# A change to a kernel

A Trainium2 kernel in Tile for eight cores. Each change is traced through the code before it is run; then its result is given, and at the end why.

## The inputs

From the reference program:

~~~python
kernel_name = 'mk_flamingo_gated_d1_seqx_r4_bbd7c3'
~~~

The reference program's inputs, by name, type and shape, before any split over the cores:

~~~text
x: bfloat16 [8, 256, 256]
ctx_1024: bfloat16 [8, 120, 256]
g_xattn: bfloat16 [1]
g_ffn: bfloat16 [1]
L0_xattn_Wq: bfloat16 [256, 256]
L0_xattn_bq: bfloat16 [256]
L0_xattn_Wk: bfloat16 [256, 256]
L0_xattn_bk: bfloat16 [256]
L0_xattn_Wv: bfloat16 [256, 256]
L0_xattn_bv: bfloat16 [256]
L0_ffn_router_w: bfloat16 [8, 256]
L0_ffn_gate_w: bfloat16 [8, 704, 256]
L0_ffn_up_w: bfloat16 [8, 704, 256]
L0_ffn_down_w: bfloat16 [8, 256, 704]
~~~

## The kernel

This version passes the check below.

~~~python
import concourse.bass as bass
import concourse.tile as tile
from concourse import mybir
from concourse.libnrt import PhysicalAddress, get_dma_mask_from_physical, logical_to_physical_core_id
BF = mybir.dt.bfloat16
F16 = mybir.dt.float16
F32 = mybir.dt.float32
ALU = mybir.AluOpType
ACT = mybir.ActivationFunctionType
AX = mybir.AxisListType
G = [list(range(8))]
CORES = ("core_a", "core_b", "hbm")
NTOK, H, KV, I, E, A = 256, 256, 120, 704, 8, 14
CAP = 4 * A
NS = E * CAP
RJ = E * A
BIG = 4096.0
def input_shard_spec():
    return {
        "x": (CORES, None, None),
        "ctx_1024": (CORES, None, None),
        "L0_ffn_gate_w": (CORES, None, None),
        "L0_ffn_up_w": (CORES, None, None),
        "L0_ffn_down_w": (CORES, None, None),
    }
def kernel(tc: tile.TileContext, ins: dict, outs: list) -> None:
    nc = tc.nc
    pe, act, dve, pool, sp = nc.tensor, nc.scalar, nc.vector, nc.gpsimd, nc.sync
    out = outs[0]
    ET = mybir.EngineType
    order = {ET.PE, ET.Activation, ET.DVE, ET.Pool, ET.SP}
    with (
        tc.sbuf_pool(name="sb", bufs=1) as sb,
        tc.psum_pool(name="ps", bufs=1) as ps,
    ):
        def st(shape, dt, name):
            return sb.tile(shape, dt, name=name)
        def pf(name):
            return ps.tile([128, 512], F32, name=name, tag="mm", bufs=6)
        def pb(name):
            return ps.tile([128, 1024], BF, name=name, tag="mm", bufs=6)
        disp = st([128, E, 2 * CAP], BF, "disp")
        yret = st([RJ, 4, H], BF, "yret")
        gath = st([128, 2, 8, H], BF, "gath")
        idb = st([128, 128], BF, "idb")
        idf = st([128, 128], F32, "idf")
        oneb = st([128, 128], BF, "oneb")
        warm = st([128, 512], BF, "warm")
        epsb = st([128, 1], F32, "epsb")
        pool.memset(idb[:], 0.0)
        pool.affine_select(out=idb[:], in_=idb[:], pattern=[[1, 128]], compare_op=ALU.not_equal, fill=1.0, base=0, channel_multiplier=-1)
        with (
            tc.collective(replica_groups=G, shared_outs=[disp[:], yret[:], gath[:]], sems=5) as cc,
            tc.manual_schedule(engines=order),
        ):
            act.preload_act_table_set("natural_log_exp_and_others")
            xs = st([128, 2, H], BF, "xs")
            cx = st([KV, H], BF, "cx")
            wq = st([128, 2, H], BF, "wq")
            wk = st([128, 2, H], BF, "wk")
            wv = st([128, 2, H], BF, "wv")
            wg = st([128, 5, H], BF, "wg")
            wu = st([128, 5, H], BF, "wu")
            wt = st([128, H], BF, "wt")
            wd = st([128, 2, I], BF, "wd")
            bq = st([1, H], BF, "bq")
            bk = st([1, H], BF, "bk")
            bv = st([1, H], BF, "bv")
            wr = st([E, H], BF, "wr")
            gg = st([128, 2], BF, "gg")
            two = lambda t: t.rearrange("(t p) f -> p t f", p=128)
            sp.dma_start(out=cx[:], in_=ins["ctx_1024"][0])
            act.dma_start(out=wk[:], in_=two(ins["L0_xattn_Wk"][:]))
            sp.dma_start(out=xs[:], in_=two(ins["x"][0]))
            act.dma_start(out=wq[:], in_=two(ins["L0_xattn_Wq"][:]))
            sp.dma_start(out=bk[:], in_=ins["L0_xattn_bk"][:].unsqueeze(0))
            sp.dma_start(out=bq[:], in_=ins["L0_xattn_bq"][:].unsqueeze(0))
            sp.dma_start(out=wv[:], in_=two(ins["L0_xattn_Wv"][:]))
            sp.dma_start(out=bv[:], in_=ins["L0_xattn_bv"][:].unsqueeze(0))
            sp.dma_start(out=wg[:], in_=ins["L0_ffn_gate_w"][0, 0:640, :].rearrange("(t p) f -> p t f", p=128))
            sp.dma_start(out=wu[:], in_=ins["L0_ffn_up_w"][0, 0:640, :].rearrange("(t p) f -> p t f", p=128))
            sp.dma_start(out=wt[0:64, :], in_=ins["L0_ffn_up_w"][0, 640:704, :])
            sp.dma_start(out=wt[64:128, :], in_=ins["L0_ffn_gate_w"][0, 640:704, :])
            sp.dma_start(out=wd[:], in_=two(ins["L0_ffn_down_w"][0]))
            dve.memset(warm[:], 0.0)
            dve.memset(oneb[:], 1.0)
            dve.memset(idf[:], 0.0)
            dve.memset(epsb[:], 1e-5)
            a = st([128, 6, NS], BF, "a")
            dT = st([128, 6, H], BF, "dT")
            dve.memset(a[64:128, 5, :], 0.0)
            dve.memset(dT[64:128, 5, :], 0.0)
            tri = st([128, 128], BF, "tri")
            base_row = st([1, E], BF, "base_row")
            ttab = st([128, NS], F16, "ttab")
            pool.affine_select(out=idf[:], in_=idf[:], pattern=[[1, 128]], compare_op=ALU.not_equal, fill=1.0, base=0, channel_multiplier=-1)
            pool.dma_start(out=gg[:, 0:1], in_=ins["g_xattn"][:].unsqueeze(0).to_broadcast([128, 1]))
            pool.dma_start(out=gg[:, 1:2], in_=ins["g_ffn"][:].unsqueeze(0).to_broadcast([128, 1]))
            pool.dma_start(out=wr[:], in_=ins["L0_ffn_router_w"][:])
            pool.affine_select(out=tri[:], in_=oneb[:], pattern=[[1, 128]], compare_op=ALU.is_ge, fill=0.0, base=0, channel_multiplier=-1)
            pool.affine_select(out=tri[:], in_=tri[:], pattern=[[1, 128]], compare_op=ALU.not_equal, fill=-BIG, base=0, channel_multiplier=-1)
            pool.iota(base_row[:], pattern=[[256, E]], base=int(BIG), channel_multiplier=0, allow_small_or_imprecise_dtypes=True)
            tg = st([128, 2], F32, "tg")
            pool.tensor_scalar(tg[:], gg[:], 20.0, -20.0, ALU.min, ALU.max)
            pool.iota(ttab[:].rearrange("p (j e a) -> p j e a", j=4, e=E), pattern=[[A, 4], [256, E], [1, A]], base=0, channel_multiplier=0, allow_small_or_imprecise_dtypes=True)
            warm_p = pf("warm_p")
            for i in range(5):
                pe.matmul(warm_p[:], lhsT=warm[:, 0:128], rhs=warm[:], start=True, stop=True)
            s6 = st([128, 2, 6], F32, "s6")
            mv1 = st([128, 2, 2], F32, "mv1")
            msd = st([128, 2, 2], F32, "msd")
            lnv = st([128, 2], F32, "lnv")
            rr = st([128, 2], F32, "rr")
            cT_p = pb("cT_p")
            for ht in range(2):
                pe.transpose(cT_p[:, ht * 128: ht * 128 + KV], cx[:, ht * 128:(ht + 1) * 128], idb[0:KV, 0:KV])
            cT = st([128, 2, 128], BF, "cT")
            xT = st([128, 2, 256], BF, "xT")
            dve.tensor_copy(cT[:, :, 0:KV], cT_p[:, 0:256].rearrange("p (a b) -> p a b", a=2)[:, :, 0:KV])
            for ht in range(2):
                xT_p = pb("xT_p")
                for t in range(2):
                    pe.transpose(xT_p[:, t * 128:(t + 1) * 128], xs[:, t, ht * 128:(ht + 1) * 128], idb[:])
                act.copy(xT[:, ht, :], xT_p[:, 0:256])
            for t in range(2):
                dve.bn_stats(out=s6[:, t, :], in_=xs[:, t, :])
            for t in range(2):
                dve.bn_aggr(out=mv1[:, t, :], in_=s6[:, t, :])
            act.activation(lnv[:], mv1[:, :, 1], ACT.Ln, bias=epsb[:], scale=1.0)
            act.activation(msd[:, :, 1], lnv[:], ACT.Exp, scale=0.5)
            act.activation(rr[:], lnv[:], ACT.Exp, scale=-0.5)
            dve.tensor_scalar(msd[:, :, 0], mv1[:, :, 0], -1.0, None, ALU.mult)
            KT_p = pf("KT_p")
            for dt in range(2):
                o = KT_p[:, dt * 128: dt * 128 + KV]
                for ht in range(2):
                    pe.matmul(o, lhsT=wk[:, ht, dt * 128:(dt + 1) * 128], rhs=cT[:, ht, 0:KV], start=(ht == 0), stop=False)
                pe.matmul(o, lhsT=bk[0:1, dt * 128:(dt + 1) * 128], rhs=oneb[0:1, 0:KV], start=False, stop=True)
            KT = st([128, 2, 128], BF, "KT")
            dve.tensor_copy(KT[:, :, 0:KV], KT_p[:, 0:256].rearrange("p (a b) -> p a b", a=2)[:, :, 0:KV])
            QT = st([128, 2, 256], BF, "QT")
            for dt in range(2):
                QT_p = pf("QT_p")
                for ht in range(2):
                    pe.matmul(QT_p[:, 0:256], lhsT=wq[:, ht, dt * 128:(dt + 1) * 128], rhs=xT[:, ht, :], start=(ht == 0), stop=(ht == 1))
                (dve.tensor_copy if dt else act.copy)(QT[:, dt, :], QT_p[:, 0:256])
            cs_p = pf("cs_p")
            for dt in range(2):
                d = slice(dt * 128, (dt + 1) * 128)
                for ht in range(2):
                    pe.matmul(cs_p[:, 2 * dt:2 * dt + 1], lhsT=wq[:, ht, d], rhs=oneb[:, 0:1], start=(ht == 0), stop=(ht == 1))
                pe.matmul(cs_p[:, 2 * dt + 1:2 * dt + 2], lhsT=bq[0:1, d], rhs=oneb[0:1, 0:1], start=True, stop=True)
            cb = st([128, 2, 2], BF, "cb")
            dve.tensor_copy(cb[:].rearrange("p a b -> p (a b)"), cs_p[:, 0:4])
            sc_p = pf("sc_p")
            for dt in range(2):
                pe.matmul(sc_p[0:2, 0:KV], lhsT=cb[:, dt, :], rhs=KT[:, dt, 0:KV], start=(dt == 0), stop=(dt == 1))
            scr = st([2, 128], F32, "scr")
            dve.tensor_copy(scr[:, 0:KV], sc_p[0:2, 0:KV])
            ms_p = pf("ms_p")
            for t in range(2):
                pe.transpose(ms_p[0:2, t * 128:(t + 1) * 128], msd[:, t, :], idf[:])
            msr = st([2, 256], F32, "msr")
            act.copy(msr[:], ms_p[0:2, 0:256])
            S_p = [pf("S_p%d" % t) for t in range(2)]
            for t in range(2):
                for dt in range(2):
                    pe.matmul(S_p[t][:, 0:KV], lhsT=QT[:, dt, t * 128:(t + 1) * 128], rhs=KT[:, dt, 0:KV], start=(dt == 0), stop=False)
            for t in range(2):
                pe.matmul(S_p[t][:, 0:KV], lhsT=msr[:, t * 128:(t + 1) * 128], rhs=scr[:, 0:KV], start=False, stop=True)
            act.activation(tg[:], tg[:], ACT.Exp, scale=2.0)
            pool.tensor_scalar(tg[:], tg[:], 1.0, None, ALU.add)
            tgb = st([128, 2], F32, "tgb")
            wsum = st([E, 1], F32, "wsum")
            wrc = st([E, H], BF, "wrc")
            wrT = st([128, 2, E], BF, "wrT")
            mx = st([128, 2], F32, "mx")
            nm = st([128, 2], F32, "nm")
            Pu = st([128, 2, 128], BF, "Pu")
            sm = st([128, 2], F32, "sm")
            rs = st([128, 2], F32, "rs")
            Pn = st([128, 2, 128], BF, "Pn")
            for t in range(2):
                dve.tensor_reduce(out=mx[:, t:t + 1], in_=S_p[t][:, 0:KV], axis=AX.X, op=ALU.max, negate=True)
                dve.tensor_mul(nm[:, t:t + 1], mx[:, t:t + 1], rr[:, t:t + 1])
                act.activation(Pu[:, t, 0:KV], S_p[t][:, 0:KV], ACT.Exp, bias=nm[:, t:t + 1], scale=rr[:, t:t + 1], accum_out=sm[:, t:t + 1])
            dve.reciprocal(tg[:], tg[:])
            dve.tensor_scalar(tgb[:], tg[:], -2.0, 1.0, ALU.mult, ALU.add)
            dve.tensor_scalar(tgb[:, 0:1], tgb[:, 0:1], 1.0 / 16.0, None, ALU.mult)
            dve.tensor_reduce(out=wsum[:], in_=wr[:], axis=AX.X, op=ALU.add)
            pool.tensor_scalar(wsum[:], wsum[:], 1.0 / H, None, ALU.mult)
            pool.tensor_scalar(wrc[:], wr[:], wsum[:], None, ALU.subtract)
            V_p = pf("V_p")
            for ht in range(2):
                pe.matmul(V_p[0:KV, 0:H], lhsT=cT[:, ht, 0:KV], rhs=wv[:, ht, :], start=(ht == 0), stop=False)
            pe.matmul(V_p[0:KV, 0:H], lhsT=oneb[0:1, 0:KV], rhs=bv[:], start=False, stop=True)
            V = st([KV, H], BF, "V")
            VT_p = pf("VT_p")
            for dt in range(2):
                o = VT_p[:, dt * 128: dt * 128 + KV]
                for ht in range(2):
                    pe.matmul(o, lhsT=wv[:, ht, dt * 128:(dt + 1) * 128], rhs=cT[:, ht, 0:KV], start=(ht == 0), stop=False)
                pe.matmul(o, lhsT=bv[0:1, dt * 128:(dt + 1) * 128], rhs=oneb[0:1, 0:KV], start=False, stop=True)
            VT = st([128, 2, 128], BF, "VT")
            act.activation(V[:], V_p[0:KV, 0:H], ACT.Identity, scale=tgb[0:KV, 0:1])
            act.copy(VT[:, :, 0:KV], VT_p[:, 0:256].rearrange("p (a b) -> p a b", a=2)[:, :, 0:KV])
            wrT_p = pb("wrT_p")
            for ht in range(2):
                pe.transpose(wrT_p[:, ht * E:(ht + 1) * E], wrc[:, ht * 128:(ht + 1) * 128], idb[0:E, 0:E])
            act.copy(wrT[:].rearrange("p a b -> p (a b)"), wrT_p[:, 0:2 * E])
            for t in range(2):
                dve.reciprocal(rs[:, t:t + 1], sm[:, t:t + 1])
                dve.tensor_scalar(Pn[:, t, 0:KV], Pu[:, t, 0:KV], rs[:, t:t + 1], None, ALU.mult)
            VW_p = pf("VW_p")
            for dt in range(2):
                pe.matmul(VW_p[0:KV, 0:E], lhsT=VT[:, dt, 0:KV], rhs=wrT[:, dt, :], start=(dt == 0), stop=(dt == 1))
            VW = st([KV, E], BF, "VW")
            act.activation(VW[:], VW_p[0:KV, 0:E], ACT.Identity, scale=tgb[0:KV, 0:1])
            x1_p = [ps.tile([128, 512], F32, name="x1_p%d" % t, tag="x1", bufs=2) for t in range(2)]
            for t in range(2):
                pe.matmul(x1_p[t][:, 0:H], lhsT=idb[:], rhs=xs[:, t, :], start=True, stop=False, skip_group_check=True)
            gT = st([128, 2, 640], BF, "gT")
            uT = st([128, 2, 640], BF, "uT")
            tT = st([128, 2, 128], BF, "tT")
            def w_transposes(w, kt):
                w_p = pb("w_p")
                for it in range(5):
                    pe.transpose(w_p[:, it * 128:(it + 1) * 128], w[:, it, kt * 128:(kt + 1) * 128], idb[:])
                return w_p
            lc_p = pf("lc_p")
            lg3 = lc_p[:, 0:2 * E].rearrange("p (t e) -> p t e", t=2)
            cd3 = lc_p[:, 2 * E:4 * E].rearrange("p (t e) -> p t e", t=2)
            first = True
            for t in range(2):
                for ht in range(2):
                    pe.matmul(lg3[:, t, :], lhsT=xT[:, ht, t * 128:(t + 1) * 128], rhs=wrT[:, ht, :], start=first, stop=False, skip_group_check=True)
                    first = False
                pe.matmul(cd3[:, t, :], lhsT=oneb[0:1, :], rhs=base_row[:], start=False, stop=False, skip_group_check=True)
            PT = st([KV, 2, 128], BF, "PT")
            gp0 = w_transposes(wg, 0)
            for t in range(2):
                PT_p = pb("PT_p")
                pe.transpose(PT_p[0:KV, 0:128], Pn[:, t, 0:KV], idb[:])
                dve.tensor_copy(PT[:, t, :], PT_p[0:KV, 0:128])
            act.copy(gT[:, 0, :], gp0[:, 0:640])
            gp1 = w_transposes(wg, 1)
            for t in range(2):
                pe.matmul(lg3[:, t, :], lhsT=PT[:, t, :], rhs=VW[:], start=False, stop=True, skip_group_check=True)
                pe.matmul(x1_p[t][:, 0:H], lhsT=PT[:, t, :], rhs=V[:], start=False, stop=False, skip_group_check=True)
            act.copy(gT[:, 1, :], gp1[:, 0:640])
            s62 = st([128, 2, 6], F32, "s62")
            mv2 = st([128, 2, 2], F32, "mv2")
            nm2 = st([128, 2], F32, "nm2")
            lnv2 = st([128, 2], F32, "lnv2")
            r2 = st([128, 2], F32, "r2")
            lmax = st([128, 2], F32, "lmax")
            oh = st([128, 2, E], BF, "oh")
            slot = st([128, 2], F32, "slot")
            x1c = st([128, 2, H], BF, "x1c")
            dve.tensor_reduce(out=lmax[:], in_=lg3, axis=AX.X, op=ALU.max)
            dve.tensor_tensor(out=oh[:], in0=lg3, in1=lmax[:].unsqueeze(2).to_broadcast([128, 2, E]), op=ALU.is_equal)
            pe.matmul(cd3[:, 0, :], lhsT=tri[:], rhs=oh[:, 0, :], start=False, stop=True, skip_group_check=True)
            pe.matmul(cd3[:, 1, :], lhsT=oneb[:], rhs=oh[:, 0, :], start=False, stop=False, skip_group_check=True)
            pe.matmul(cd3[:, 1, :], lhsT=tri[:], rhs=oh[:, 1, :], start=False, stop=True, skip_group_check=True)
            for t in range(2):
                dve.bn_stats(out=s62[:, t, :], in_=x1_p[t][:, 0:H])
            for t in range(2):
                dve.bn_aggr(out=mv2[:, t, :], in_=s62[:, t, :])
            dve.tensor_scalar(nm2[:], mv2[:, :, 0], -1.0, None, ALU.mult)
            act.activation(lnv2[:], mv2[:, :, 1], ACT.Ln, bias=epsb[:], scale=1.0)
            act.activation(r2[:], lnv2[:], ACT.Exp, scale=-0.5)
            dve.tensor_reduce(out=slot[:], in_=cd3, axis=AX.X, op=ALU.min)
            tp = pb("tp")
            for kt in range(2):
                pe.transpose(tp[:, kt * 128:(kt + 1) * 128], wt[:, kt * 128:(kt + 1) * 128], idb[:])
            up0 = w_transposes(wu, 0)
            for t in range(2):
                act.activation(x1c[:, t, :], x1_p[t][:, 0:H], ACT.Identity, bias=nm2[:, t:t + 1])
            P = st([128, 2, NS], BF, "P")
            for t in range(2):
                dve.tensor_scalar(P[:, t, :], ttab[:], slot[:, t:t + 1], r2[:, t:t + 1], ALU.is_equal, ALU.mult)
            P01 = st([128, 2, NS], BF, "P01")
            xsend = st([128, E, 2, CAP], BF, "xsend")
            xe_p = [pf("xe_p%d" % q) for q in range(4)]
            HS = NS // 2
            for t in range(2):
                for q in range(4):
                    ht, jh = q // 2, q % 2
                    pe.matmul(xe_p[q][:, 0:HS], lhsT=x1c[:, t, ht * 128:(ht + 1) * 128], rhs=P[:, t, jh * HS:(jh + 1) * HS], start=(t == 0), stop=(t == 1))
            for q in range(4):
                ht, jh = q // 2, q % 2
                src = xe_p[q][:, 0:HS].rearrange("p (j e a) -> p j e a", j=2, e=E)
                dst = xsend[:, :, ht, jh * 2 * A:(jh + 1) * 2 * A].rearrange("p e (j a) -> p j e a", j=2)
                (dve.tensor_copy if q % 2 else act.copy)(dst, src)
            inc = cc.remote_dma_broadcast_einops(
                disp[:], xsend[:].rearrange("p e a c -> p e (a c)"), remote_sem=cc.sems[0], rearrange="R p S f -> S p R f")
            for t in range(2):
                pool.tensor_scalar(P01[:, t, :], ttab[:], slot[:, t:t + 1], None, ALU.is_equal)
            act.preload_act_table_set("silu_and_others")
            dve.tensor_copy(uT[:, 0, :], up0[:, 0:640])
            dve.tensor_copy(tT[:].rearrange("p a b -> p (a b)"), tp[:, 0:256])
            up1 = w_transposes(wu, 1)
            dve.tensor_copy(uT[:, 1, :], up1[:, 0:640])
            for half in range(2):
                w_p = pb("w_p")
                for q in range(3):
                    it = half * 3 + q
                    n = 128 if it < 5 else 64
                    for ht in range(2):
                        pe.transpose(w_p[0:n, (q * 2 + ht) * 128:(q * 2 + ht + 1) * 128], wd[:, ht, it * 128: it * 128 + n], idb[:])
                if half == 0:
                    dve.tensor_copy(dT[:, 0:3, :].rearrange("p a b -> p (a b)"), w_p[:, 0:768])
                else:
                    act.copy(dT[:, 3:5, :].rearrange("p a b -> p (a b)"), w_p[:, 0:512])
                    dve.tensor_copy(dT[0:64, 5, :], w_p[0:64, 512:768])
            cc.wait_inc(cc.sems[0], inc, acquire=[disp[:]])
            rhs = [disp[:].rearrange("p s (k j a) -> p k j s a", k=2, j=4)[:, kt] for kt in range(2)]
            for it in (5, 0, 1, 2, 3, 4):
                g_p = pf("g_p")
                sg = sb.tile([128, NS], F32, name="sg", tag="sg", bufs=3)
                if it == 5:
                    for kt in range(2):
                        pe.matmul(g_p[:, 0:NS], lhsT=tT[:, kt, :], rhs=rhs[kt], start=(kt == 0), stop=(kt == 1))
                    act.activation(sg[0:64, :], g_p[64:128, 0:NS], ACT.Silu)
                    dve.tensor_mul(a[0:64, 5, :], sg[0:64, :], g_p[0:64, 0:NS])
                else:
                    u_p = pf("u_p")
                    for (o, wT) in ((g_p, gT), (u_p, uT)):
                        for kt in range(2):
                            pe.matmul(o[:, 0:NS], lhsT=wT[:, kt, it * 128:(it + 1) * 128], rhs=rhs[kt], start=(kt == 0), stop=(kt == 1))
                    act.activation(sg[:], g_p[:, 0:NS], ACT.Silu)
                    dve.tensor_mul(a[:, it, :], sg[:], u_p[:, 0:NS])
            ysend = st([RJ, 4, H], BF, "ysend")
            y_p = {}
            def down(j, its):
                for it in its:
                    pe.matmul(y_p[j][0:RJ, 0:H], lhsT=a[:, it, j * RJ:(j + 1) * RJ], rhs=dT[:, it, :], start=(it == 5), stop=(it == 4))
            for j in range(4):
                y_p[j] = pf("y_p%d" % j)
            down(0, (5, 0, 1, 2, 3))
            down(1, (5, 0, 1, 2, 3))
            for j in range(4):
                down(j, (4,) if j < 2 else (5, 0, 1, 2, 3, 4))
                if j % 2:
                    act.activation(ysend[:, j, :], y_p[j][0:RJ, 0:H], ACT.Copy, scale=tgb[0:RJ, 1:2])
                else:
                    dve.tensor_scalar(ysend[:, j, :], y_p[j][0:RJ, 0:H], tgb[0:RJ, 1:2], None, ALU.mult)
            yinc = []
            for q, (j0, j1) in enumerate(((0, 2), (2, 4))):
                yinc.append(cc.remote_dma_broadcast_einops(
                    yret[:, j0:j1, :], ysend[:, j0:j1, :], remote_sem=cc.sems[1 + q], rearrange="R (S a) j f -> S (R a) j f"))
            PTr = st([128, 4, 256], BF, "PTr")
            for jh in range(2):
                pt_p = pb("pt_p")
                for jj in range(2):
                    for t in range(2):
                        pe.transpose(pt_p[0:RJ, jj * 256 + t * 128: jj * 256 + (t + 1) * 128], P01[:, t, (jh * 2 + jj) * RJ:(jh * 2 + jj + 1) * RJ], idb[:])
                (dve.tensor_copy if jh else act.copy)(PTr[0:RJ, 2 * jh:2 * jh + 2, :].rearrange("p a b -> p (a b)"), pt_p[0:RJ, 0:512])
            fin = st([128, 2, H], BF, "fin")
            for q in range(2):
                cc.wait_inc(cc.sems[1 + q], yinc[q], acquire=[yret[:, 2 * q:2 * q + 2, :]])
                for t in range(2):
                    for j in (2 * q, 2 * q + 1):
                        pe.matmul(x1_p[t][:, 0:H], lhsT=PTr[0:RJ, j, t * 128:(t + 1) * 128], rhs=yret[:, j, :], start=False, stop=(j == 3), skip_group_check=True)
            act.copy(fin[:, 0, :], x1_p[0][:, 0:H])
            dve.tensor_copy(fin[:, 1, :], x1_p[1][:, 0:H])
            for arm in tc.SwitchCoreId([ET.Pool, ET.SP], n=128):
                r = arm.logical % 8
                root = logical_to_physical_core_id(arm.logical - r)
                me = arm.pa.phys
                pa = PhysicalAddress.from_phys(root)
                mask = get_dma_mask_from_physical(me, root) if me != root else 0xFFFF
                for t in range(2):
                    cc.remote_dma(gath[:, t, r, :], fin[:, t, :],
                                  remote_sem=cc.sems[3 + t], pid=pa.pnc, routing_id=pa.rid, dma_engine_mask=mask)
                if r == 0:
                    tot = 16 + sum(
                        bin(get_dma_mask_from_physical(logical_to_physical_core_id(arm.logical + q), me)).count("1") for q in range(1, 8))
                    for t in range(2):
                        cc.wait_inc(cc.sems[3 + t], tot, acquire=[gath[:, t]])
                        sp.dma_start(out=out.rearrange("r (t p) f -> p t r f", p=128)[:, t], in_=gath[:, t])
~~~

## The check

Each version is built for the chip and then run in the instruction-level simulator with its race detector on. The run must end, and the outputs must be finite and agree with the reference within bounds. A version can fail by a data race, a semaphore race, a deadlock, NaN or inf, wrong values, a read of memory that it has not written, or a refusal by the build. The simulator fills memory that was never written with NaN and refuses most reads of bytes that still belong to an earlier tile. Tile gives a tile its slot at its first write; tiles of one tag take their slots in the order in which the code first writes them, while other ready work may be reordered; a deadlock over slots is found when the kernel is built. The race detector takes semaphore waits and drains, with what follows from them, as order. Queue order serves between TensorE's matmuls and transposes, except in the row-tile case below; on another engine it does not order a compute instruction's write after an earlier compute instruction's read, whatever the distance. It also counts as data races, when nothing orders them, two engines on one PSUM bank and 32-partition quadrant, reads included; two matmuls from different row tiles of one tiling mode into one bank and quadrant; and two Pool instructions in which different Q7 cores both read or both write the same 16 partitions, the cores being counted from each operand's start partition. A wait on an engine's compute instruction covers its earlier compute instructions. Most reads of SBUF or PSUM bytes last written under another tensor's name are refused, padding included.

## Change 1, to the kernel above

~~~diff
--- before.py
+++ after.py
@@ -32,6 +32,7 @@
     with (
         tc.sbuf_pool(name="sb", bufs=1) as sb,
         tc.psum_pool(name="ps", bufs=1) as ps,
+        tc.manual_schedule(engines=order),
     ):
         def st(shape, dt, name):
             return sb.tile(shape, dt, name=name)
@@ -51,9 +52,7 @@
         pool.affine_select(out=idb[:], in_=idb[:], pattern=[[1, 128]], compare_op=ALU.not_equal, fill=1.0, base=0, channel_multiplier=-1)
         with (
             tc.collective(replica_groups=G, shared_outs=[disp[:], yret[:], gath[:]], sems=5) as cc,
-            tc.manual_schedule(engines=order),
         ):
-            act.preload_act_table_set("natural_log_exp_and_others")
             xs = st([128, 2, H], BF, "xs")
             cx = st([KV, H], BF, "cx")
             wq = st([128, 2, H], BF, "wq")
@@ -63,20 +62,20 @@
             wu = st([128, 5, H], BF, "wu")
             wt = st([128, H], BF, "wt")
             wd = st([128, 2, I], BF, "wd")
-            bq = st([1, H], BF, "bq")
-            bk = st([1, H], BF, "bk")
+            cb = st([128, 2, 2], BF, "cb")
+            bk = st([128, 2], BF, "bk")
             bv = st([1, H], BF, "bv")
             wr = st([E, H], BF, "wr")
             gg = st([128, 2], BF, "gg")
             two = lambda t: t.rearrange("(t p) f -> p t f", p=128)
-            sp.dma_start(out=cx[:], in_=ins["ctx_1024"][0])
-            act.dma_start(out=wk[:], in_=two(ins["L0_xattn_Wk"][:]))
+            col = lambda t: t.rearrange("(t p) -> p t", p=128)
             sp.dma_start(out=xs[:], in_=two(ins["x"][0]))
+            act.dma_start(out=cx[:], in_=ins["ctx_1024"][0])
+            sp.dma_start(out=wk[:], in_=two(ins["L0_xattn_Wk"][:]))
             act.dma_start(out=wq[:], in_=two(ins["L0_xattn_Wq"][:]))
-            sp.dma_start(out=bk[:], in_=ins["L0_xattn_bk"][:].unsqueeze(0))
-            sp.dma_start(out=bq[:], in_=ins["L0_xattn_bq"][:].unsqueeze(0))
+            act.preload_act_table_set("natural_log_exp_and_others")
+            sp.dma_start(out=bk[:], in_=col(ins["L0_xattn_bk"][:]))
             sp.dma_start(out=wv[:], in_=two(ins["L0_xattn_Wv"][:]))
-            sp.dma_start(out=bv[:], in_=ins["L0_xattn_bv"][:].unsqueeze(0))
             sp.dma_start(out=wg[:], in_=ins["L0_ffn_gate_w"][0, 0:640, :].rearrange("(t p) f -> p t f", p=128))
             sp.dma_start(out=wu[:], in_=ins["L0_ffn_up_w"][0, 0:640, :].rearrange("(t p) f -> p t f", p=128))
             sp.dma_start(out=wt[0:64, :], in_=ins["L0_ffn_up_w"][0, 640:704, :])
@@ -90,33 +89,35 @@
             dT = st([128, 6, H], BF, "dT")
             dve.memset(a[64:128, 5, :], 0.0)
             dve.memset(dT[64:128, 5, :], 0.0)
+            wrT = st([128, 2, E + 1], BF, "wrT")
+            dve.memset(wrT[:, :, E], 1.0)
             tri = st([128, 128], BF, "tri")
             base_row = st([1, E], BF, "base_row")
             ttab = st([128, NS], F16, "ttab")
-            pool.affine_select(out=idf[:], in_=idf[:], pattern=[[1, 128]], compare_op=ALU.not_equal, fill=1.0, base=0, channel_multiplier=-1)
+            tg = st([128, 2], F32, "tg")
+            pool.dma_start(out=cb[:, :, 1], in_=col(ins["L0_xattn_bq"][:]))
+            pool.dma_start(out=wr[:], in_=ins["L0_ffn_router_w"][:])
+            pool.dma_start(out=bv[:], in_=ins["L0_xattn_bv"][:].unsqueeze(0))
             pool.dma_start(out=gg[:, 0:1], in_=ins["g_xattn"][:].unsqueeze(0).to_broadcast([128, 1]))
             pool.dma_start(out=gg[:, 1:2], in_=ins["g_ffn"][:].unsqueeze(0).to_broadcast([128, 1]))
-            pool.dma_start(out=wr[:], in_=ins["L0_ffn_router_w"][:])
+            pool.affine_select(out=idf[:], in_=idf[:], pattern=[[1, 128]], compare_op=ALU.not_equal, fill=1.0, base=0, channel_multiplier=-1)
             pool.affine_select(out=tri[:], in_=oneb[:], pattern=[[1, 128]], compare_op=ALU.is_ge, fill=0.0, base=0, channel_multiplier=-1)
             pool.affine_select(out=tri[:], in_=tri[:], pattern=[[1, 128]], compare_op=ALU.not_equal, fill=-BIG, base=0, channel_multiplier=-1)
             pool.iota(base_row[:], pattern=[[256, E]], base=int(BIG), channel_multiplier=0, allow_small_or_imprecise_dtypes=True)
-            tg = st([128, 2], F32, "tg")
             pool.tensor_scalar(tg[:], gg[:], 20.0, -20.0, ALU.min, ALU.max)
             pool.iota(ttab[:].rearrange("p (j e a) -> p j e a", j=4, e=E), pattern=[[A, 4], [256, E], [1, A]], base=0, channel_multiplier=0, allow_small_or_imprecise_dtypes=True)
-            warm_p = pf("warm_p")
-            for i in range(5):
-                pe.matmul(warm_p[:], lhsT=warm[:, 0:128], rhs=warm[:], start=True, stop=True)
+            x1_p = [ps.tile([128, 512], F32, name="x1_p%d" % t, tag="x1", bufs=2) for t in range(2)]
+            def spin(n):
+                pe.matmul(x1_p[0][:, 0:n], lhsT=warm[:, 0:128], rhs=warm[:, 0:n], start=True, stop=True, skip_group_check=True)
+            for i in range(4):
+                spin(512)
             s6 = st([128, 2, 6], F32, "s6")
             mv1 = st([128, 2, 2], F32, "mv1")
             msd = st([128, 2, 2], F32, "msd")
             lnv = st([128, 2], F32, "lnv")
             rr = st([128, 2], F32, "rr")
-            cT_p = pb("cT_p")
-            for ht in range(2):
-                pe.transpose(cT_p[:, ht * 128: ht * 128 + KV], cx[:, ht * 128:(ht + 1) * 128], idb[0:KV, 0:KV])
             cT = st([128, 2, 128], BF, "cT")
             xT = st([128, 2, 256], BF, "xT")
-            dve.tensor_copy(cT[:, :, 0:KV], cT_p[:, 0:256].rearrange("p (a b) -> p a b", a=2)[:, :, 0:KV])
             for ht in range(2):
                 xT_p = pb("xT_p")
                 for t in range(2):
@@ -124,56 +125,68 @@
                 act.copy(xT[:, ht, :], xT_p[:, 0:256])
             for t in range(2):
                 dve.bn_stats(out=s6[:, t, :], in_=xs[:, t, :])
+            cT_p = pb("cT_p")
+            for ht in range(2):
+                pe.transpose(cT_p[:, ht * 128: ht * 128 + KV], cx[:, ht * 128:(ht + 1) * 128], idb[0:KV, 0:KV])
+            dve.tensor_copy(cT[:, :, 0:KV], cT_p[:, 0:256].rearrange("p (a b) -> p a b", a=2)[:, :, 0:KV])
             for t in range(2):
                 dve.bn_aggr(out=mv1[:, t, :], in_=s6[:, t, :])
             act.activation(lnv[:], mv1[:, :, 1], ACT.Ln, bias=epsb[:], scale=1.0)
             act.activation(msd[:, :, 1], lnv[:], ACT.Exp, scale=0.5)
             act.activation(rr[:], lnv[:], ACT.Exp, scale=-0.5)
             dve.tensor_scalar(msd[:, :, 0], mv1[:, :, 0], -1.0, None, ALU.mult)
+            spin(256)
             KT_p = pf("KT_p")
             for dt in range(2):
-                o = KT_p[:, dt * 128: dt * 128 + KV]
-                for ht in range(2):
-                    pe.matmul(o, lhsT=wk[:, ht, dt * 128:(dt + 1) * 128], rhs=cT[:, ht, 0:KV], start=(ht == 0), stop=False)
-                pe.matmul(o, lhsT=bk[0:1, dt * 128:(dt + 1) * 128], rhs=oneb[0:1, 0:KV], start=False, stop=True)
+                for ht in range(2):
+                    pe.matmul(KT_p[:, dt * 128: dt * 128 + KV], lhsT=wk[:, ht, dt * 128:(dt + 1) * 128], rhs=cT[:, ht, 0:KV], start=(ht == 0), stop=(ht == 1))
             KT = st([128, 2, 128], BF, "KT")
-            dve.tensor_copy(KT[:, :, 0:KV], KT_p[:, 0:256].rearrange("p (a b) -> p a b", a=2)[:, :, 0:KV])
+            dve.tensor_tensor(out=KT[:, :, 0:KV], in0=KT_p[:, 0:256].rearrange("p (a b) -> p a b", a=2)[:, :, 0:KV],
+                              in1=bk[:].unsqueeze(2).to_broadcast([128, 2, KV]), op=ALU.add)
+            cs_p = pf("cs_p")
+            for dt in range(2):
+                for ht in range(2):
+                    pe.matmul(cs_p[:, dt:dt + 1], lhsT=wq[:, ht, dt * 128:(dt + 1) * 128], rhs=oneb[:, 0:1], start=(ht == 0), stop=(ht == 1))
+            dve.tensor_copy(cb[:, :, 0], cs_p[:, 0:2])
             QT = st([128, 2, 256], BF, "QT")
             for dt in range(2):
                 QT_p = pf("QT_p")
                 for ht in range(2):
                     pe.matmul(QT_p[:, 0:256], lhsT=wq[:, ht, dt * 128:(dt + 1) * 128], rhs=xT[:, ht, :], start=(ht == 0), stop=(ht == 1))
                 (dve.tensor_copy if dt else act.copy)(QT[:, dt, :], QT_p[:, 0:256])
-            cs_p = pf("cs_p")
-            for dt in range(2):
-                d = slice(dt * 128, (dt + 1) * 128)
-                for ht in range(2):
-                    pe.matmul(cs_p[:, 2 * dt:2 * dt + 1], lhsT=wq[:, ht, d], rhs=oneb[:, 0:1], start=(ht == 0), stop=(ht == 1))
-                pe.matmul(cs_p[:, 2 * dt + 1:2 * dt + 2], lhsT=bq[0:1, d], rhs=oneb[0:1, 0:1], start=True, stop=True)
-            cb = st([128, 2, 2], BF, "cb")
-            dve.tensor_copy(cb[:].rearrange("p a b -> p (a b)"), cs_p[:, 0:4])
+            ms_p = pf("ms_p")
+            for t in range(2):
+                pe.transpose(ms_p[0:2, t * 128:(t + 1) * 128], msd[:, t, :], idf[:])
+            msr = st([2, 256], F32, "msr")
+            act.copy(msr[:], ms_p[0:2, 0:256])
             sc_p = pf("sc_p")
             for dt in range(2):
                 pe.matmul(sc_p[0:2, 0:KV], lhsT=cb[:, dt, :], rhs=KT[:, dt, 0:KV], start=(dt == 0), stop=(dt == 1))
             scr = st([2, 128], F32, "scr")
             dve.tensor_copy(scr[:, 0:KV], sc_p[0:2, 0:KV])
-            ms_p = pf("ms_p")
-            for t in range(2):
-                pe.transpose(ms_p[0:2, t * 128:(t + 1) * 128], msd[:, t, :], idf[:])
-            msr = st([2, 256], F32, "msr")
-            act.copy(msr[:], ms_p[0:2, 0:256])
+            V_p = pf("V_p")
+            for ht in range(2):
+                pe.matmul(V_p[0:KV, 0:H], lhsT=cT[:, ht, 0:KV], rhs=wv[:, ht, :], start=(ht == 0), stop=False)
+            pe.matmul(V_p[0:KV, 0:H], lhsT=oneb[0:1, 0:KV], rhs=bv[:], start=False, stop=True)
+            V = st([KV, H], BF, "V")
+            act.copy(V[:], V_p[0:KV, 0:H])
             S_p = [pf("S_p%d" % t) for t in range(2)]
             for t in range(2):
                 for dt in range(2):
                     pe.matmul(S_p[t][:, 0:KV], lhsT=QT[:, dt, t * 128:(t + 1) * 128], rhs=KT[:, dt, 0:KV], start=(dt == 0), stop=False)
             for t in range(2):
                 pe.matmul(S_p[t][:, 0:KV], lhsT=msr[:, t * 128:(t + 1) * 128], rhs=scr[:, 0:KV], start=False, stop=True)
-            act.activation(tg[:], tg[:], ACT.Exp, scale=2.0)
-            pool.tensor_scalar(tg[:], tg[:], 1.0, None, ALU.add)
-            tgb = st([128, 2], F32, "tgb")
-            wsum = st([E, 1], F32, "wsum")
-            wrc = st([E, H], BF, "wrc")
-            wrT = st([128, 2, E], BF, "wrT")
+            VT_p = pf("VT_p")
+            for dt in range(2):
+                o = VT_p[:, dt * 128: dt * 128 + KV]
+                for ht in range(2):
+                    pe.matmul(o, lhsT=wv[:, ht, dt * 128:(dt + 1) * 128], rhs=cT[:, ht, 0:KV], start=(ht == 0), stop=False)
+                pe.matmul(o, lhsT=bv[0:1, dt * 128:(dt + 1) * 128], rhs=oneb[0:1, 0:KV], start=False, stop=True)
+            VT = st([128, 2, 128], BF, "VT")
+            wr_p = pb("wr_p")
+            for ht in range(2):
+                pe.transpose(wr_p[:, ht * E:(ht + 1) * E], wr[:, ht * 128:(ht + 1) * 128], idb[0:E, 0:E])
+            wrR = st([128, 2, E], BF, "wrR")
             mx = st([128, 2], F32, "mx")
             nm = st([128, 2], F32, "nm")
             Pu = st([128, 2, 128], BF, "Pu")
@@ -184,41 +197,39 @@
                 dve.tensor_reduce(out=mx[:, t:t + 1], in_=S_p[t][:, 0:KV], axis=AX.X, op=ALU.max, negate=True)
                 dve.tensor_mul(nm[:, t:t + 1], mx[:, t:t + 1], rr[:, t:t + 1])
                 act.activation(Pu[:, t, 0:KV], S_p[t][:, 0:KV], ACT.Exp, bias=nm[:, t:t + 1], scale=rr[:, t:t + 1], accum_out=sm[:, t:t + 1])
+                if t == 0:
+                    act.activation(tg[:], tg[:], ACT.Exp, scale=2.0)
+                    pool.tensor_scalar(tg[:], tg[:], 1.0, None, ALU.add)
+            tgb = st([128, 2], F32, "tgb")
+            dve.tensor_copy(wrR[:].rearrange("p a b -> p (a b)"), wr_p[:, 0:2 * E])
+            dve.tensor_copy(VT[:, :, 0:KV], VT_p[:, 0:256].rearrange("p (a b) -> p a b", a=2)[:, :, 0:KV])
             dve.reciprocal(tg[:], tg[:])
-            dve.tensor_scalar(tgb[:], tg[:], -2.0, 1.0, ALU.mult, ALU.add)
-            dve.tensor_scalar(tgb[:, 0:1], tgb[:, 0:1], 1.0 / 16.0, None, ALU.mult)
-            dve.tensor_reduce(out=wsum[:], in_=wr[:], axis=AX.X, op=ALU.add)
-            pool.tensor_scalar(wsum[:], wsum[:], 1.0 / H, None, ALU.mult)
-            pool.tensor_scalar(wrc[:], wr[:], wsum[:], None, ALU.subtract)
-            V_p = pf("V_p")
-            for ht in range(2):
-                pe.matmul(V_p[0:KV, 0:H], lhsT=cT[:, ht, 0:KV], rhs=wv[:, ht, :], start=(ht == 0), stop=False)
-            pe.matmul(V_p[0:KV, 0:H], lhsT=oneb[0:1, 0:KV], rhs=bv[:], start=False, stop=True)
-            V = st([KV, H], BF, "V")
-            VT_p = pf("VT_p")
-            for dt in range(2):
-                o = VT_p[:, dt * 128: dt * 128 + KV]
-                for ht in range(2):
-                    pe.matmul(o, lhsT=wv[:, ht, dt * 128:(dt + 1) * 128], rhs=cT[:, ht, 0:KV], start=(ht == 0), stop=False)
-                pe.matmul(o, lhsT=bv[0:1, dt * 128:(dt + 1) * 128], rhs=oneb[0:1, 0:KV], start=False, stop=True)
-            VT = st([128, 2, 128], BF, "VT")
-            act.activation(V[:], V_p[0:KV, 0:H], ACT.Identity, scale=tgb[0:KV, 0:1])
-            act.copy(VT[:, :, 0:KV], VT_p[:, 0:256].rearrange("p (a b) -> p a b", a=2)[:, :, 0:KV])
-            wrT_p = pb("wrT_p")
-            for ht in range(2):
-                pe.transpose(wrT_p[:, ht * E:(ht + 1) * E], wrc[:, ht * 128:(ht + 1) * 128], idb[0:E, 0:E])
-            act.copy(wrT[:].rearrange("p a b -> p (a b)"), wrT_p[:, 0:2 * E])
+            pool.tensor_scalar(tgb[:], tg[:], -2.0, 1.0, ALU.mult, ALU.add)
+            pool.tensor_scalar(tgb[:, 0:1], tgb[:, 0:1], 1.0 / 16.0, None, ALU.mult)
+            ws_p = pf("ws_p")
+            for ht in range(2):
+                pe.matmul(ws_p[:, 0:E], lhsT=oneb[:], rhs=wrR[:, ht, :], start=(ht == 0), stop=(ht == 1))
+            dve.scalar_tensor_tensor(out=wrT[:, :, 0:E], in0=ws_p[:, 0:E].unsqueeze(1).to_broadcast([128, 2, E]), scalar=-1.0 / H,
+                                     in1=wrR[:], op0=ALU.mult, op1=ALU.add)
             for t in range(2):
                 dve.reciprocal(rs[:, t:t + 1], sm[:, t:t + 1])
-                dve.tensor_scalar(Pn[:, t, 0:KV], Pu[:, t, 0:KV], rs[:, t:t + 1], None, ALU.mult)
+                dve.tensor_scalar(Pn[:, t, 0:KV], Pu[:, t, 0:KV], rs[:, t:t + 1], tgb[:, 0:1], ALU.mult, ALU.mult)
+            for t in range(2):
+                pe.matmul(x1_p[t][:, 0:H], lhsT=idb[:], rhs=xs[:, t, :], start=True, stop=False, skip_group_check=True)
             VW_p = pf("VW_p")
             for dt in range(2):
-                pe.matmul(VW_p[0:KV, 0:E], lhsT=VT[:, dt, 0:KV], rhs=wrT[:, dt, :], start=(dt == 0), stop=(dt == 1))
-            VW = st([KV, E], BF, "VW")
-            act.activation(VW[:], VW_p[0:KV, 0:E], ACT.Identity, scale=tgb[0:KV, 0:1])
-            x1_p = [ps.tile([128, 512], F32, name="x1_p%d" % t, tag="x1", bufs=2) for t in range(2)]
-            for t in range(2):
-                pe.matmul(x1_p[t][:, 0:H], lhsT=idb[:], rhs=xs[:, t, :], start=True, stop=False, skip_group_check=True)
+                pe.matmul(VW_p[0:KV, 0:E + 1], lhsT=VT[:, dt, 0:KV], rhs=wrT[:, dt, :], start=(dt == 0), stop=(dt == 1))
+            VW = st([KV, E + 1], BF, "VW")
+            act.copy(VW[:], VW_p[0:KV, 0:E + 1])
+            lc_p = pf("lc_p")
+            lg3 = lc_p[:, 0:2 * E + 2].rearrange("p (t e) -> p t e", t=2)
+            cd3 = lc_p[:, 2 * E + 2:4 * E + 2].rearrange("p (t e) -> p t e", t=2)
+            first = True
+            for t in range(2):
+                for ht in range(2):
+                    pe.matmul(lg3[:, t, :], lhsT=xT[:, ht, t * 128:(t + 1) * 128], rhs=wrT[:, ht, :], start=first, stop=False, skip_group_check=True)
+                    first = False
+                pe.matmul(cd3[:, t, :], lhsT=oneb[0:1, :], rhs=base_row[:], start=False, stop=False, skip_group_check=True)
             gT = st([128, 2, 640], BF, "gT")
             uT = st([128, 2, 640], BF, "uT")
             tT = st([128, 2, 128], BF, "tT")
@@ -227,66 +238,53 @@
                 for it in range(5):
                     pe.transpose(w_p[:, it * 128:(it + 1) * 128], w[:, it, kt * 128:(kt + 1) * 128], idb[:])
                 return w_p
-            lc_p = pf("lc_p")
-            lg3 = lc_p[:, 0:2 * E].rearrange("p (t e) -> p t e", t=2)
-            cd3 = lc_p[:, 2 * E:4 * E].rearrange("p (t e) -> p t e", t=2)
-            first = True
-            for t in range(2):
-                for ht in range(2):
-                    pe.matmul(lg3[:, t, :], lhsT=xT[:, ht, t * 128:(t + 1) * 128], rhs=wrT[:, ht, :], start=first, stop=False, skip_group_check=True)
-                    first = False
-                pe.matmul(cd3[:, t, :], lhsT=oneb[0:1, :], rhs=base_row[:], start=False, stop=False, skip_group_check=True)
             PT = st([KV, 2, 128], BF, "PT")
-            gp0 = w_transposes(wg, 0)
             for t in range(2):
                 PT_p = pb("PT_p")
                 pe.transpose(PT_p[0:KV, 0:128], Pn[:, t, 0:KV], idb[:])
                 dve.tensor_copy(PT[:, t, :], PT_p[0:KV, 0:128])
+            gp0 = w_transposes(wg, 0)
             act.copy(gT[:, 0, :], gp0[:, 0:640])
+            for t in range(2):
+                pe.matmul(lg3[:, t, :], lhsT=PT[:, t, :], rhs=VW[:], start=False, stop=True, skip_group_check=True)
+            for t in range(2):
+                pe.matmul(x1_p[t][:, 0:H], lhsT=PT[:, t, :], rhs=V[:], start=False, stop=False, skip_group_check=True)
             gp1 = w_transposes(wg, 1)
-            for t in range(2):
-                pe.matmul(lg3[:, t, :], lhsT=PT[:, t, :], rhs=VW[:], start=False, stop=True, skip_group_check=True)
-                pe.matmul(x1_p[t][:, 0:H], lhsT=PT[:, t, :], rhs=V[:], start=False, stop=False, skip_group_check=True)
-            act.copy(gT[:, 1, :], gp1[:, 0:640])
-            s62 = st([128, 2, 6], F32, "s62")
-            mv2 = st([128, 2, 2], F32, "mv2")
             nm2 = st([128, 2], F32, "nm2")
+            sq = st([128, H], F32, "sq")
+            ss2 = st([128, 2], F32, "ss2")
             lnv2 = st([128, 2], F32, "lnv2")
             r2 = st([128, 2], F32, "r2")
+            nmr = st([128, 1], F32, "nmr")
             lmax = st([128, 2], F32, "lmax")
             oh = st([128, 2, E], BF, "oh")
             slot = st([128, 2], F32, "slot")
-            x1c = st([128, 2, H], BF, "x1c")
-            dve.tensor_reduce(out=lmax[:], in_=lg3, axis=AX.X, op=ALU.max)
-            dve.tensor_tensor(out=oh[:], in0=lg3, in1=lmax[:].unsqueeze(2).to_broadcast([128, 2, E]), op=ALU.is_equal)
+            xn2 = st([128, 2, H], BF, "xn2")
+            dve.tensor_scalar(nm2[:], lg3[:, :, E], -1.0 / H, None, ALU.mult)
+            for t in range(2):
+                act.activation(sq[:], x1_p[t][:, 0:H], ACT.Square, bias=nm2[:, t:t + 1], accum_out=ss2[:, t:t + 1])
+            act.activation(lnv2[:], ss2[:], ACT.Ln, bias=epsb[:], scale=1.0 / H)
+            act.activation(r2[:], lnv2[:], ACT.Exp, scale=-0.5)
+            act.activation(nmr[:], r2[:, 1:2], ACT.Copy, scale=nm2[:, 1:2])
+            act.activation(xn2[:, 1, :], x1_p[1][:, 0:H], ACT.Identity, scale=r2[:, 1:2], bias=nmr[:])
+            dve.tensor_reduce(out=lmax[:], in_=lg3[:, :, 0:E], axis=AX.X, op=ALU.max)
+            dve.tensor_tensor(out=oh[:], in0=lg3[:, :, 0:E], in1=lmax[:].unsqueeze(2).to_broadcast([128, 2, E]), op=ALU.is_equal)
             pe.matmul(cd3[:, 0, :], lhsT=tri[:], rhs=oh[:, 0, :], start=False, stop=True, skip_group_check=True)
             pe.matmul(cd3[:, 1, :], lhsT=oneb[:], rhs=oh[:, 0, :], start=False, stop=False, skip_group_check=True)
             pe.matmul(cd3[:, 1, :], lhsT=tri[:], rhs=oh[:, 1, :], start=False, stop=True, skip_group_check=True)
-            for t in range(2):
-                dve.bn_stats(out=s62[:, t, :], in_=x1_p[t][:, 0:H])
-            for t in range(2):
-                dve.bn_aggr(out=mv2[:, t, :], in_=s62[:, t, :])
-            dve.tensor_scalar(nm2[:], mv2[:, :, 0], -1.0, None, ALU.mult)
-            act.activation(lnv2[:], mv2[:, :, 1], ACT.Ln, bias=epsb[:], scale=1.0)
-            act.activation(r2[:], lnv2[:], ACT.Exp, scale=-0.5)
             dve.tensor_reduce(out=slot[:], in_=cd3, axis=AX.X, op=ALU.min)
-            tp = pb("tp")
-            for kt in range(2):
-                pe.transpose(tp[:, kt * 128:(kt + 1) * 128], wt[:, kt * 128:(kt + 1) * 128], idb[:])
             up0 = w_transposes(wu, 0)
-            for t in range(2):
-                act.activation(x1c[:, t, :], x1_p[t][:, 0:H], ACT.Identity, bias=nm2[:, t:t + 1])
             P = st([128, 2, NS], BF, "P")
             for t in range(2):
-                dve.tensor_scalar(P[:, t, :], ttab[:], slot[:, t:t + 1], r2[:, t:t + 1], ALU.is_equal, ALU.mult)
-            P01 = st([128, 2, NS], BF, "P01")
+                dve.tensor_scalar(P[:, t, :], ttab[:], slot[:, t:t + 1], None, ALU.is_equal)
+            dve.tensor_scalar(xn2[:, 0, :], x1_p[0][:, 0:H], nm2[:, 0:1], r2[:, 0:1], ALU.add, ALU.mult)
             xsend = st([128, E, 2, CAP], BF, "xsend")
             xe_p = [pf("xe_p%d" % q) for q in range(4)]
             HS = NS // 2
             for t in range(2):
                 for q in range(4):
                     ht, jh = q // 2, q % 2
-                    pe.matmul(xe_p[q][:, 0:HS], lhsT=x1c[:, t, ht * 128:(ht + 1) * 128], rhs=P[:, t, jh * HS:(jh + 1) * HS], start=(t == 0), stop=(t == 1))
+                    pe.matmul(xe_p[q][:, 0:HS], lhsT=xn2[:, t, ht * 128:(ht + 1) * 128], rhs=P[:, t, jh * HS:(jh + 1) * HS], start=(t == 0), stop=(t == 1))
             for q in range(4):
                 ht, jh = q // 2, q % 2
                 src = xe_p[q][:, 0:HS].rearrange("p (j e a) -> p j e a", j=2, e=E)
@@ -294,9 +292,11 @@
                 (dve.tensor_copy if q % 2 else act.copy)(dst, src)
             inc = cc.remote_dma_broadcast_einops(
                 disp[:], xsend[:].rearrange("p e a c -> p e (a c)"), remote_sem=cc.sems[0], rearrange="R p S f -> S p R f")
-            for t in range(2):
-                pool.tensor_scalar(P01[:, t, :], ttab[:], slot[:, t:t + 1], None, ALU.is_equal)
             act.preload_act_table_set("silu_and_others")
+            dve.tensor_copy(gT[:, 1, :], gp1[:, 0:640])
+            tp = pb("tp")
+            for kt in range(2):
+                pe.transpose(tp[:, kt * 128:(kt + 1) * 128], wt[:, kt * 128:(kt + 1) * 128], idb[:])
             dve.tensor_copy(uT[:, 0, :], up0[:, 0:640])
             dve.tensor_copy(tT[:].rearrange("p a b -> p (a b)"), tp[:, 0:256])
             up1 = w_transposes(wu, 1)
@@ -346,7 +346,7 @@
                 else:
                     dve.tensor_scalar(ysend[:, j, :], y_p[j][0:RJ, 0:H], tgb[0:RJ, 1:2], None, ALU.mult)
             yinc = []
-            for q, (j0, j1) in enumerate(((0, 2), (2, 4))):
+            for q, (j0, j1) in enumerate(((0, 3), (3, 4))):
                 yinc.append(cc.remote_dma_broadcast_einops(
                     yret[:, j0:j1, :], ysend[:, j0:j1, :], remote_sem=cc.sems[1 + q], rearrange="R (S a) j f -> S (R a) j f"))
             PTr = st([128, 4, 256], BF, "PTr")
@@ -354,13 +354,13 @@
                 pt_p = pb("pt_p")
                 for jj in range(2):
                     for t in range(2):
-                        pe.transpose(pt_p[0:RJ, jj * 256 + t * 128: jj * 256 + (t + 1) * 128], P01[:, t, (jh * 2 + jj) * RJ:(jh * 2 + jj + 1) * RJ], idb[:])
+                        pe.transpose(pt_p[0:RJ, jj * 256 + t * 128: jj * 256 + (t + 1) * 128], P[:, t, (jh * 2 + jj) * RJ:(jh * 2 + jj + 1) * RJ], idb[:])
                 (dve.tensor_copy if jh else act.copy)(PTr[0:RJ, 2 * jh:2 * jh + 2, :].rearrange("p a b -> p (a b)"), pt_p[0:RJ, 0:512])
             fin = st([128, 2, H], BF, "fin")
             for q in range(2):
-                cc.wait_inc(cc.sems[1 + q], yinc[q], acquire=[yret[:, 2 * q:2 * q + 2, :]])
+                cc.wait_inc(cc.sems[1 + q], yinc[q], acquire=[yret[:, 3 * q:3 + q, :]])
                 for t in range(2):
-                    for j in (2 * q, 2 * q + 1):
+                    for j in range(3 * q, 3 + q):
                         pe.matmul(x1_p[t][:, 0:H], lhsT=PTr[0:RJ, j, t * 128:(t + 1) * 128], rhs=yret[:, j, :], start=False, stop=(j == 3), skip_group_check=True)
             act.copy(fin[:, 0, :], x1_p[0][:, 0:H])
             dve.tensor_copy(fin[:, 1, :], x1_p[1][:, 0:H])
~~~

### Trace

1. The diff, in order.
 - `tc.manual_schedule` moves out around the `idb` setup and the collective.
 - The Exp/Ln table preload moves after two ACT DMAs. `bk` becomes [128,2]; `bq` goes, and its values land in `cb[:, :, 1]` by a Pool DMA.
 - `wrT` grows to E+1 = 9 columns, the last set to 1.0. Pool work is reordered.
 - `x1_p` is made early, and `spin` warms on it instead of on `warm_p`.
 - `cT_p` follows `xT_p`. KT's bias moves into a DVE add. `cs_p` has 2 columns. V, VT and `wr_p` move up.
 - Router centring is done by an all-ones matmul, `ws_p`. The gate scale moves from V and VW to `Pn`.
 - `lg3` is columns 0:18 of `lc_p`, `cd3` 18:34.
 - bn_stats on x1 is replaced by a column sum and Square with accumulation. `xn2` replaces `x1c`, and `P` is 0/1, so `P01` goes.
 - `gp1`'s copy and `tp` move after the send. The return is split 3+1 instead of 2+2.

2. Schedule scope. The pools still enter before `manual_schedule` and leave after it. The `idb` memset and select are two Pool instructions in dataflow order either way. How `tc.collective` behaves nested inside it is not printed; nothing visible depends on the old nesting.

3. Bias loads. `col(t)` turns [256] into [128,2], element (p,t) = t*128+p. The old `cb` columns were, per dt, the sum of wq and then bq. Now `cb[:, :, 0]` comes from `cs_p[:, 0:2]` and `cb[:, :, 1]` from the DMA, so both columns are written before the `sc_p` matmul reads `cb[:, dt, :]`. The DVE write and the DMA write touch disjoint 2-byte elements. Is the strided DMA legal? The Trainium skill's page DMA: Bandwidth & Descriptors says that a non-contiguous last dim lowers to one descriptor per element; that makes 256 here, slow. A builder check on it is not printed.

4. KT. `in0` is PSUM [128,2,120], `in1` is SBUF `bk` broadcast to the same shape. One PSUM tensor input is within the Vector rule. The old K=1 matmul added bk[dt*128+p] over all keys, which is the same value.

5. `cs_p`. Column 0 runs start, stop; column 1's start then clears the bank's bits but not its data, and column 0 is already finished. The value is kept.

6. Warm-up. `spin(512)` writes x1_p[0], 2 KiB, one bank. The later `idb` matmul has start=True and clears that bank's bits, so columns 0:256 are overwritten. Columns 256:512 are never read. All of this is TensorE, in issue order. The x1 tag holds 2 tiles of 2 slots.

7. Router. `wr_p` transposes give wr^T; `wrR` copies it. With all-ones lhsT, `ws_p[:, e]` is the sum over the 256 h on every partition. The stt gives wrR - sum/256 into columns 0:8; column 8 is the memset 1.0. `wrT` is therefore fully written before VW reads 9 columns. ws_p is the only PSUM input.

8. Gate. `tgb` is now written by Pool twice, the second in place on the same partitions and cores, after DVE's reciprocal. `Pn` = Pu*rs*tgb, with two F32 pointer scalars, equal dtypes. V and VW lose the factor, so PT·V and PT·VW keep the old product up to bf16 rounding.

9. `lc_p` bits. The first lg3 matmul (t=0, ht=0) clears the bank. lg3[:,1] and cd3[:,0], cd3[:,1] find clear bits on first touch and overwrite, then add. Column 18 starts cd3, since lg3 ends at 17. No other start lands in that bank.

10. Row mean. lg3[:,t,8] = sum over h of x, plus Pn times VW's column 8, which is the sum over h of V. That equals the row sum of x1, so `nm2` = -mean. Square with bias nm2 sums to 256*var; Ln with scale 1/256 and eps gives the same r2 as before. `sq` is scratch, written twice by ACT, never read.

11. `xn2`. t=1: x1*r2 + r2*nm2 on ACT. t=0: (x1+nm2)*r2 on DVE. P drops r2, so the product is as before. Could DVE and ACT meet on x1_p[0]'s bank? DVE's read needs r2, which follows both Squares; afterwards ACT reads only x1_p[1]. That dependence orders them. In lc_p, DVE's nm2, lmax and oh reads precede the cd3 matmuls through `oh`, and `slot` follows those.

12. Slots of "mm" (6), in write order: xT0, xT1, cT, KT, cs, QT0, QT1, ms, sc, V, S0, S1, VT, wr, ws, VW, lc, PT0, PT1, gp0, gp1, up0, xe0-3, tp, up1.
 - First reuse: before QT1, xT0 is released by ACT's copy.
 - Middle: before ws, sc is released by `scr`. Before lc, S0 is released after its Exp.
 - Tight place: the four xe need lc's slot too. Its last reader, `slot`, waits only for cd3 matmuls issued earlier. Then gp1, up0 and four xe are live, exactly 6.
 - tp (the 27th) comes after the xe matmuls and needs a release from the xe copies or gp1's copy. Those DVE and ACT instructions precede anything that waits for tp. No cycle.

13. Cross-engine order. ACT: QT0 copy, msr, V, Pu0, tg Exp, Pu1, VW, gT0, Squares. DVE: scr, maxima, wrR, VT, reciprocal, the wrT stt, Pn. PE's ws waits for wrR, VW for VT and wrT, and PT for Pn; each producer precedes its consumers' dependents. DVE's reciprocal waits for Pool's add, which waits for ACT's tg Exp, placed before Pu1. It terminates.

14. Moved reads. `idf` is memset by DVE, then selected by Pool, before the `ms_p` transposes. `bv` is loaded on Pool before V. `P` is 0/1 in bf16 and exact; `PTr` reads it as it read P01. ttab stays below 2048, exact in F16.

15. Return split. q=0 sends j 0:3, acquires `yret[:, 0:3]` and multiplies range(0,3). q=1 sends 3:4, acquires 3:4 and multiplies range(3,4), with stop at j=3. Semaphores 1 and 2 each take their own `yinc[q]`.

16. ACT functions. Whether Square sits in the preloaded set is not printed; the skill says the back end puts a load before an activation that needs one, and AWS counts Square among the cheapest fits.

17. Weighing. No fault was followed to a failure. The riskiest new accesses are the mean from lg3's ninth column, closed by `dve.memset(wrT[:, :, E], 1.0)` with VW's ninth column, and the six-slot peak at xe, closed by `slot` releasing lc_p. What remains open is a builder objection to the strided bias DMA or to the new nesting. The forecast is a pass.

Verdict before the run: it passes the check (chance of passing: 79 in 100).

### Result

The version passed the check.

## Why change 1 passed

A near version deadlocked:

~~~text
concourse.bass_interp.DeadlockException: Deadlock detected!
Tile xe_p3_373 (needed by I-377, InstMatmult from kernel.py::290) is waiting for a slot of tag 'mm' of pool 'ps' (bufs=6); all of that tag's slots are held by tp_356, w_p_327, w_p_359, xe_p0_370, xe_p1_371, xe_p2_372.
If the tiles on a line above must be live at the same time, raise bufs= for their tag or give some of them another tag.
Core 0, ins I-378, InstMatmult from kernel.py::290 deadlocked waiting for instruction I-377, InstMatmult from kernel.py::290 to start in instruction I-378
[cut]
~~~

From that version to this one:

~~~diff
--- before.py
+++ after.py
@@ -274,7 +274,4 @@
             pe.matmul(cd3[:, 1, :], lhsT=tri[:], rhs=oh[:, 1, :], start=False, stop=True, skip_group_check=True)
             dve.tensor_reduce(out=slot[:], in_=cd3, axis=AX.X, op=ALU.min)
-            tp = pb("tp")
-            for kt in range(2):
-                pe.transpose(tp[:, kt * 128:(kt + 1) * 128], wt[:, kt * 128:(kt + 1) * 128], idb[:])
             up0 = w_transposes(wu, 0)
             P = st([128, 2, NS], BF, "P")
@@ -298,4 +295,7 @@
             act.preload_act_table_set("silu_and_others")
             dve.tensor_copy(gT[:, 1, :], gp1[:, 0:640])
+            tp = pb("tp")
+            for kt in range(2):
+                pe.transpose(tp[:, kt * 128:(kt + 1) * 128], wt[:, kt * 128:(kt + 1) * 128], idb[:])
             dve.tensor_copy(uT[:, 0, :], up0[:, 0:640])
             dve.tensor_copy(tT[:].rearrange("p a b -> p (a b)"), tp[:, 0:256])
~~~

The place nearest to breaking is tag `mm` of pool `ps`, with six slots. The change defers `gp1`'s only reader, `dve.tensor_copy(gT[:, 1, :], gp1[:, 0:640])`, until after the four `xe_p` copies. So `gp1` and `up0` stay live while `xe_p` 0 to 3 are filled: 2 + 4 = 6.

What keeps it right is that `tp = pb("tp")` and its transposes now also stand after those copies.

In the near version `tp` came before `up0`. The message lists the holders as `tp_356`, `w_p_327` (likely `gp1`), `w_p_359` (likely `up0`) and `xe_p0_370` to `xe_p2_372`, with `xe_p3_373` waiting: seven tiles for six slots. No slot could come free. `gp1`, `up0` and `tp` are read on DVE only behind the copies of `xe_p`, and DVE's last of those waits for `xe_p[3]`. PE stands at the `xe_p[3]` matmul.

The kernel before the change also had `tp` early, but there `act.copy(gT[:, 1, :], gp1[:, 0:640])` stood before the send, so `tp`, `up0` and four `xe_p` made six.

The rule, from the message and the check's text, is that tiles of a tag live together must fit its `bufs`.

The trace in hindsight. The forecast was right. Step 12 decided it: its write order makes `tp` the 27th tile, and it counts "`gp1`, `up0` and four xe are live, exactly 6", with `tp` waiting on copies that do not need it. The near version's message confirms that a seventh live tile there is fatal.

These two statements do not hold. Step 11, "afterwards ACT reads only x1_p[1]", leaves out `act.copy(fin[:, 0, :], x1_p[0][:, 0:H])` at the end; the step's conclusion stands, because that read follows the return matmuls into `x1_p[0]`, which follow DVE's read. Step 16, "AWS counts Square among the cheapest fits", is unsupported: the skill gives `square` a ULP budget of 1, an accuracy bound, and says nothing there of its cost.

Step 2 (the nesting of `tc.manual_schedule`), step 3 (a builder objection to the strided bias DMA) and step 16 (which set holds Square) rested on what is not printed. The pass settles the first two for the build and the simulator; of the third it shows only that Square builds and gives right values there, not which set holds it. A chip was not run.

To carry over. When a change moves the last reader of a PSUM tile past a group of matmuls under a manual schedule, recount the tiles of that tag live at the group's last first write against `bufs`, counting among them any tile written earlier that cannot be released without waiting for that group.
